# A change to a kernel

A Trainium2 kernel in raw Bass. Each change is traced through the code before it is run; then its result is given, and at the end why.

## The inputs

From the reference program:

~~~python
kernel_name = 'mk_adaln_d1_jaxref_r4_22f9aa'
~~~

The reference program's inputs, by name, type and shape:

~~~text
L0_attn_x: float32 [2, 1024, 512]
L0_attn_Wq: float32 [512, 512]
L0_attn_Wk: float32 [32, 512]
L0_attn_Wv: float32 [32, 512]
L0_attn_Wo: float32 [512, 512]
L0_attn_w_pre: float32 [512]
L0_attn_w_qn: float32 [32]
L0_attn_w_kn: float32 [32]
L0_ffn_router_weight: float32 [64, 512]
L0_ffn_e_bias: float32 [64]
L0_ffn_w_gate: float32 [64, 512, 176]
L0_ffn_w_up: float32 [64, 512, 176]
L0_ffn_w_down: float32 [64, 176, 512]
L0_ffn_sh_gate: float32 [512, 176]
L0_ffn_sh_up: float32 [512, 176]
L0_ffn_sh_down: float32 [176, 512]
L0_c: float32 [2, 512]
L0_wmod: float32 [512, 3072]
~~~

## The kernel

This version passes the check below. Parts that the changes do not touch are left out, as marked.

~~~python
import concourse.bass as bass
from concourse import mybir
from contextlib import ExitStack
B, S, D = 2, 1024, 512
H, HD = 16, 32
P = 128
NTOK = B * S
TPB = S // P
NT = NTOK // P
CH = 512
TPC = CH // P
QC = S // CH
KC = D // P
GH = 4
NG = H // GH
E, EI, TOPK, GROUPS, TOPG = 64, 176, 8, 8, 4
CAP = 2 * 1024 * TOPK // E
HALVES = CAP // P
NSLOT = E * CAP
ROUTED_SCALE = 2.5
LN_EPS, RMS_EPS = 1e-5, 1e-6
# ... lines 22 to 25 left out
UNITS_B = sum(NG * 2 * TPC * (qc + 1) for qc in range(QC))
PVS_B = UNITS_B // 2
# ... lines 28 to 34 left out
def build_program(nc, x, c_t, wmod, wq_t, wkv_t, wo_t, w_pre, w_qn, w_kn, router_t, e_bias,
                  gate_up, w_down, sh_gate_up, sh_down, consts, masks, tokids, slot_init, out):
    f32, f32r, bf16, i32 = mybir.dt.float32, mybir.dt.float32r, mybir.dt.bfloat16, mybir.dt.int32
    ALU, ACT, AX = mybir.AluOpType, mybir.ActivationFunctionType, mybir.AxisListType
# ... lines 39 to 44 stand in the diff
        def sem(name):
            return ctx.enter_context(nc.semaphore(name))
        def sb(where, name, shape, dt=f32):
# ... lines 48 to 57 stand in the diff
        upper_b = sb(ctx, "upper_b", [P, P], bf16)
        ones_b = sb(ctx, "ones_b", [P, P], bf16)
        ones = sb(ctx, "ones", [P, HD])
        mhalf = sb(ctx, "mhalf", [P, NT + 1])
# ... lines 62 to 69 left out
        att = ExitStack()
        kpad = sb(att, "kpad", [P, GH, S], f32r)
        qs = sb(att, "qs", [P, 2, H, P])
        wq = sb(att, "wq", [P, KC, D])
# ... lines 74 to 76 left out
        qh = sb(att, "qh", [P, H, HD])
        qpT = sb(att, "qpT", [P, NG, P], f32r)
        qk = sb(att, "qk", [P, H + 1, HD])
        t1 = sb(att, "t1", [P, H + 1, HD])
        t2 = sb(att, "t2", [P, H + 1, HD])
        qr = sb(att, "qr", [P, H + 1, HD])
        xn = sb(att, "xn", [P, 2, D])
        hT = sb(att, "hT", [P, 2, KC, P])
# ... lines 85 to 93 stand in the diff
        wpre = sb(pre, "wpre", [P, KC])
        silu_c = sb(pre, "silu_c", [P, KC, B])
        st = sb(pre, "st", [P, NT, 6])
        pre.close()
# ... lines 98 to 129 left out
        qT = sb(att, "qT", [P, H, CH], f32r)
        probs = sb(att, "probs", [P, 2, GH, CH])
        h2 = sb(att, "h2", [P, 2, D])
        h2T = sb(att, "h2T", [P, 2, KC, P])
        kT = sb(att, "kT", [P, S], f32r)
        v_sb = sb(att, "v_sb", [P, TPB, HD])
        oT = sb(att, "oT", [P, QC, NG, CH])
        osq = sb(att, "osq", [P, CH])
        scratch = sb(att, "scratch", [P, CH])
        st2 = sb(att, "st2", [P, 2, 6])
        mv2 = sb(att, "mv2", [P, 2, 2])
        ve2 = sb(att, "ve2", [P, 2])
        rstd2 = sb(att, "rstd2", [P, 2])
        oms = sb(att, "oms", [P, TPC])
        orstd = sb(att, "orstd", [P, QC, TPC])
# ... lines 145 to 151 stand in the diff
        pay = sb(att, "pay", [P, TPB], i32)
        att.close()
        moe = ExitStack()
# ... lines 155 to 181 left out
        fin_acc = sb(fin, "fin_acc", [P, NT // TPC, TPC, D])
        fin.close()
        ps = ctx.enter_context(nc.psum_tensor("ps", [P, 8, 512], f32))
# ... lines 185 to 190 stand in the diff
        erow = con[:, C_EROW:C_TRI]
        tri = con[:, C_TRI:C_TRASH].rearrange("p (a b) -> p a b", b=GROUPS)
        trash = con[:, C_TRASH:NCONST].rearrange("p (t j) -> p t j", j=TOPK)
        s_mod_in = sem("s_mod_in")
        s_rows_in = [sem(f"s_rows_in{k}") for k in range(2)]
        s_small = sem("s_small")
        s_x = sem("s_x")
        s_slot_init = sem("s_slot_init")
        s_init = sem("s_init")
        s_weights = sem("s_weights")
        s_h2_out = [sem(f"s_h2_out{p}") for p in range(2)]
        s_wts, s_wts_out = sem("s_wts"), sem("s_wts_out")
        s_slot = sem("s_slot")
        s_slots_in = sem("s_slots_in")
        s_sh_w = sem("s_sh_w")
        s_wu = [sem(f"s_wu{p}") for p in range(2)]
        s_wd = [sem(f"s_wd{p}") for p in range(2)]
        s_xg = [sem(f"s_xg{p}") for p in range(2)]
        s_eg = [sem(f"s_eg{p}") for p in range(2)]
# ... lines 210 to 217 stand in the diff
             "max", "nmax", "st", "qT"))
        s_sc, s_exp, s_mask, s_pv, s_on, s_sq = (sem("s_" + n) for n in ("sc", "exp", "mask", "pv", "on", "sq"))
        (s_oss, s_oms, s_orstd, s_at, s_atd, s_var2, s_rstd2, s_h2, s_h2t, s_h2T, s_lg, s_ex, s_sel, s_pos,
         s_pay) = (sem("s_" + n) for n in (
             "oss", "oms", "orstd", "at", "atd", "var2", "rstd2", "h2", "h2t", "h2T", "lg", "ex", "sel", "pos",
             "pay"))
        s_T, s_xa, s_xd, s_gu, s_act, s_hidden, s_hh, s_hid, s_dn, s_ya, s_yd = (sem("s_e" + n) for n in (
            "T", "xa", "xd", "gu", "act", "hidden", "hh", "hid", "dn", "ya", "yd"))
        s_guh, s_gul, s_dh, s_dl, s_dp, s_shh, s_shl = (sem("s_" + n) for n in (
            "guh", "gul", "dh", "dl", "dp", "shh", "shl"))
        s_from, s_to, s_fin = sem("s_from"), sem("s_to"), sem("s_fin")
        s_ot = sem("s_ot")
        s_yfree = sem("s_yfree")
        s_step = sem("s_step")
        def hold(eng, semaphore, value):
            eng.wait_ge(semaphore, value)
            eng.sem_inc(s_step, 1)
        def xtile(t):
# ... lines 236 to 241 stand in the diff
        SLOTTED = 16 * TPB * TOPK
        block = ctx.enter_context(nc.Block())
        @block.sync
        def _(sp):
            sp.dma_start(ct_s[:, :, :], c_t).then_inc(s_mod_in, 16)
            wv = wmod.rearrange("(c p) n -> p c n", p=P)
            xv = x.rearrange("(t p) n -> p t n", p=P)
            sp.dma_start(wmod_s[:, :, 0:2 * D], wv[:, :, 0:2 * D]).then_inc(s_mod_in, 16)
            for c in range(4):
                sp.dma_start(xres[:, 4 * c:4 * c + 4, :], xv[:, 4 * c:4 * c + 4, :]).then_inc(s_x, 16)
            for k in range(2):
# ... lines 253 to 258 stand in the diff
                         zeros[:, 0:D + E].unsqueeze(1).to_broadcast([P, EXTRA // P, D + E])).then_inc(s_init, 16)
            sp.dma_start(acc_dram.rearrange("(t p) n -> p t n", p=P),
                         zeros[:, 0:D].unsqueeze(1).to_broadcast([P, (NTOK + EXTRA) // P, D])).then_inc(s_init, 16)
            with sp.Fori(0, B) as b:
                with sp.Fori(0, TPC) as ii:
                    t = b * TPB + ii
                    sp.wait_ge(s_h2, t + 1)
                    sp.dma_start(h2_dram[ds(t * P, P), 0:D], h2[:, 0, :]).then_inc(s_h2_out[0], 16)
                for ii in range(TPC):
                    t = b * TPB + (TPC + ii)
                    sp.wait_ge(s_h2, t + 1)
                    sp.dma_start(h2_dram[ds(t * P, P), 0:D], h2[:, ii % 2, :]).then_inc(s_h2_out[ii % 2], 16)
                sp.wait_ge(s_wts, b + 1)
                sp.dma_start(h2_dram[ds(b * S, S), D:D + E].rearrange("(t p) e -> p t e", p=P), wts[:, :, :])\
                  .then_inc(s_wts_out, 16)
            sp.wait_ge(s_lg, NT)
            sp.dma_start(sh_gu[:, :, :], sh_gate_up).then_inc(s_sh_w, 16)
# ... lines 276 to 297 left out
            with sp.Fori(0, E // 2 - 1) as i:
                for p in range(2):
# ... lines 300 to 302 left out
                    sp.wait_ge(s_dl, e + 1)
                    sp.wait_ge(s_dp, e + 1)
                    load_down(e + 2, p)
            sp.wait_ge(s_added, 16 * HALVES * E)
            av = acc_dram[0:NTOK, :].rearrange("(t p) n -> p t n", p=P)
            for c in range(NT // TPC):
                sp.dma_start(fin_acc[:, c, :, :], av[:, TPC * c:TPC * c + TPC, :]).then_inc(s_fin_in[c], 16)
            sp.wait_ge(s_out, 16 * (NT // TPC))
        @block.gpsimd
        def _(pool):
            def inv_sqrt(dst, src, n):
                return pool.tensor_tensor(dst, src, mhalf[:, 0:n], ALU.pow)
            def fill_slots(ii):
                for j in range(TOPK):
                    pool.indirect_dma_start(
                        out=slot_dram, out_offset=bass.IndirectOffsetOnAxis(ap=idx8[:, ii, j:j + 1], axis=0),
                        in_=pay[:, ii:ii + 1], in_offset=None).then_inc(s_slot, 16)
# ... lines 320 to 325 stand in the diff
                inv_sqrt(rr[:, :], ms[:, :], H + 1).then_inc(s_rr, 1)
# ... lines 327 to 366 stand in the diff
            pool.wait_ge(s_pay, B + 1)
            for i in range(TPB):
                fill_slots(i)
            pool.wait_ge(s_slot, SLOTTED * (B + 1))
# ... lines 371 to 373 left out
            pool.wait_ge(s_wts_out, 16 * B)
            pool.wait_ge(s_init, 32)
            def gather(e, q):
                hold(pool, s_xd, e + (NSH - 1))
                pool.tensor_copy(from_ix[q][:, :], slots[:, ds(e * HALVES, HALVES)]).then_inc(s_from, 1)
# ... lines 379 to 415 left out
        def _(act):
# ... lines 417 to 422 left out
            act.dma_start(wkn_s[:, :], w_kn.unsqueeze(0).to_broadcast([P, HD])).then_inc(s_small, 16)
            act.dma_start(wq[:, :, :], wq_t).then_inc(s_weights, 16)
# ... lines 425 to 428 left out
            act.activation(silu_c[:, :, :], ct_s[:, :, :], ACT.Silu).then_inc(s_silu, 1)
            def modulate(b, i):
# ... lines 431 to 433 left out
                for cc in range(KC):
                    last = act.activation(hT[:, i % 2, cc, :], ps[:, 6, cc * P:(cc + 1) * P], ACT.Identity,
                                          bias=mcol[:, 0, cc, ds(b, 1)], scale=mcol[:, 1, cc, ds(b, 1)])
                last.then_inc(s_hT, 1)
            def project(b, i):
                t = b * TPB + i
# ... lines 440 to 452 stand in the diff
                    last = act.activation(kpad[r, j, i * P:i * P + P], ps[r, 7, P:2 * P], ACT.Copy)
                last.then_inc(s_packT, 1)
            def stack(b, i):
                ii = i % TPC
# ... lines 457 to 479 stand in the diff
                act.wait_ge(s_h2t, t + 1)
                act.activation(h2T[:, slot, :, :], ps[:, bank, :].rearrange("p (c t) -> p c t", t=P), ACT.Copy)\
                   .then_inc(s_h2T, 1)
            with act.Fori(0, B) as b:
                hold(act, s_wts_out, b * 16)
                modulate(b, 0)
                modulate(b, 1)
                project(b, 0)
# ... lines 488 to 501 stand in the diff
                hold(act, s_lg, (b + 1) * TPB)
                act.activation(ex[:, :, :], ps[:, 7, :].rearrange("p (t e) -> p t e", e=E), ACT.Exp,
                               scale=-1.0).then_inc(s_ex, 1)
            flat = "p a n -> p (a n)"
            def rows_hi(n, p):
                hold(act, s_gu, n + 1)
                act.wait_ge(s_T, n + 3)
                act.activation(x_hi[p][:, :, :].rearrange(flat), pair(0).rearrange(flat), ACT.Copy).then_inc(s_xa, 1)
# ... lines 510 to 540 left out
            def step(n, p):
# ... lines 542 to 574 left out
        def _(pe):
            pe.wait_ge(s_silu, 1)
            for m in range(2):
                for cc in range(KC):
                    for k in range(KC):
                        col = (m * KC + cc) * B
# ... lines 581 to 598 stand in the diff
            pe.sem_inc(s_pv, 2)
            def turn_x(b, i):
                t = b * TPB + i
                pe.wait_ge(s_hT, t)
# ... lines 603 to 606 left out
            def project(b, i, step):
                t = b * TPB + i
                cc = step % KC
# ... lines 610 to 616 stand in the diff
                    if step == 2 * KC - 1:
                        last.then_inc(s_q, 1)
            def pack(b, i):
# ... lines 620 to 704 stand in the diff
                for g in range(NG):
                    last = pe.matmul(ps[:, bank, :], rows_t[:, g, :], wo[:, g, :], start=(g == 0), stop=(g == NG - 1))
                last.then_inc(s_at, 1)
            def turn(t, bank, slot):
# ... lines 709 to 726 left out
            def count(b):
                pe.wait_ge(s_sel, b + 1)
                for i in range(TPB):
                    dst = ps[:, 7, i * E:(i + 1) * E]
# ... lines 731 to 735 left out
            with pe.Fori(0, B) as b:
                turn_x(b, 0)
                turn_x(b, 1)
                pe.wait_ge(s_pay, b + 1)
                for step in range(2 * KC):
                    project(b, 0, step)
                turn_x(b, 2)
                pe.wait_ge(s_qk, b * TPB + 1)
# ... lines 744 to 758 stand in the diff
            pe.sem_inc(s_T, 2)
            pe.sem_inc(s_gu, 2)
            pe.sem_inc(s_dn, 2)
# ... lines 762 to 770 left out
            def up(n, p, w_hi, w_lo):
# ... lines 772 to 777 left out
                def products(to, k):
                    dst, col, wide = to
# ... lines 780 to 838 left out
        def _(dve):
# ... lines 840 to 849 left out
            dve.tensor_copy(bias_b[:, :], mask_s[:, 0:P])
            dve.tensor_copy(upper_b[:, :], mask_s[:, P:2 * P])
            dve.drain()
            dve.memset(ks[:, 3 * HD:3 * HD + 2], 1.0)
# ... lines 854 to 863 stand in the diff
            dve.tensor_scalar(mcol[:, 1, :, :], cols[:, 1, :, :], 1.0, None, ALU.add).then_inc(s_modv, 1)
            dve.wait_ge(s_x, 64)
            for t in range(NT):
                dve.bn_stats(st[:, t, :], xres[:, t, :])
            dve.memset(pay[:, :], 0)
            dve.tensor_scalar(idx8[:, :, :], trash, -1.0, None, ALU.add).then_inc(s_pay, 1)
            dve.drain()
            for t in range(NT):
# ... lines 872 to 901 stand in the diff
                t = b * TPB + i
                dve.tensor_scalar(xn[:, i % 2, :], xtile(t), mv[:, ds(t, 1), 0], rstd[:, ds(t, 1)],
                                  ALU.subtract, ALU.mult).then_inc(s_xn, 1)
            def rotate(b, i):
                t = b * TPB + i
                half = HD // 2
                shape = [P, H + 1, half]
                dve.drain()
                dve.wait_ge(s_qk, t + 1)
# ... lines 911 to 913 left out
                dve.tensor_tensor(t2[:, :, half:HD], qk[:, :, 0:half],
                                  sin[:, i, half:HD].unsqueeze(1).to_broadcast(shape), ALU.mult).then_inc(s_rope, 1)
# ... lines 916 to 923 left out
            def split(b, i):
                t = b * TPB + i
                q_parts = qs[:, i % 2, :, :]
# ... lines 927 to 934 left out
                dve.wait_ge(s_pack, t)
# ... lines 936 to 942 left out
                dve.tensor_tensor(ks[:, HD:2 * HD].bitcast(f32r), t1[:, H, :], ks[:, 0:HD], ALU.subtract)\
                   .then_inc(s_parts, 1)
            def row_max(b, i):
                t = b * TPB + i
# ... lines 947 to 988 stand in the diff
                                         ALU.mult, ALU.mult).then_inc(s_atd, 1)
                dve.drain()
                xt = xtile(t)
                dve.tensor_tensor(xt, xt, scratch[:, :], ALU.add)
                dve.drain()
                dve.bn_stats(st2[:, slot, :], xt)
                dve.drain()
                dve.bn_aggr(mv2[:, slot, :], st2[:, slot, :])
                dve.drain()
                dve.tensor_scalar(ve2[:, slot:slot + 1], mv2[:, slot, 1:2], LN_EPS, None, ALU.add).then_inc(s_var2, 1)
            def shift(b, qc, ii, slot):
                t = b * TPB + (ii + qc * TPC)
                row = h2[:, slot, :]
                dve.wait_ge(s_rstd2, t + 1)
                dve.wait_ge(s_init, 32)
                dve.wait_ge(s_h2_out[slot], (b * STORED[slot] + (ii if qc == 0 else TPC * (1 - slot) + ii // 2)) * 16)
                dve.wait_ge(s_h2t, b * TPB + (ii if qc == 0 else TPC + max(ii - 1, 0)))
                dve.tensor_scalar(row, xtile(t), mv2[:, slot, 0:1], rstd2[:, slot:slot + 1], ALU.subtract, ALU.mult)
                dve.drain()
                dve.tensor_tensor(row, row, rows(b, cscale), ALU.mult)
                dve.drain()
                dve.tensor_tensor(row, row, rows(b, sbias), ALU.add).then_inc(s_h2, 1)
            def route(b):
# ... lines 1012 to 1095 left out
                dve.scalar_tensor_tensor(idx8[:, :, :], key8[:, :, :], -1.0, miss8[:, :, :], ALU.add, ALU.add)\
                   .then_inc(s_pay, 1)
            dve.wait_ge(s_rstd, 1)
            with dve.Fori(0, B) as b:
                normalise(b, 0)
                normalise(b, 1)
                rotate(b, 0)
                normalise(b, 2)
                for i in range(TPB):
# ... lines 1105 to 1114 stand in the diff
                        residual(b, 1, ii + 1, OUT_BANKS[ii + 1], (ii + 1) % 2)
                    shift(b, 1, ii, ii % 2)
                route(b)
# ... lines 1118 to 1121 left out
            dve.sem_inc(s_hidden, 2)
            flat = "p a n -> p (a n)"
# ... lines 1124 to 1126 left out
            def rows_lo(n, p):
                dve.wait_ge(s_xa, n + 1)
                lo_part(x_lo[p], pair(0), x_hi[p]).then_inc(s_xd, 1)
# ... lines 1130 to 1152 left out
            def step(n, p, expert=None):
# ... lines 1154 to 1212 left out
def shape_constants(np):
# ... lines 1214 to 1230 left out
    slot = (NTOK + (np.arange(E * HALVES) % HALVES)[None, :] * P + p[:, None]).astype(np.int32)
    return con, masks, tokid, slot
def kernel(**inputs):
# ... lines 1234 to 1238 left out
    con, masks, tokid, slot = shape_constants(np)
# ... lines 1240 to 1269 left out
~~~

## The check

Each version is built for the chip and then run in the instruction-level simulator with its race detector on. The run must end, and the outputs must be finite and agree with the reference within bounds. A version can fail by a data race, a semaphore race, a deadlock, NaN or inf, wrong values, a read of memory that it has not written, or a refusal by the build. The simulator fills memory that was never written with NaN and refuses most reads of bytes that still belong to an earlier tile.

## Change 1, to the kernel above

~~~diff
--- before.py
+++ after.py
@@ -39,6 +39,7 @@
     ds = bass.ds
     h2_dram = nc.dram_tensor("h2_dram", [NTOK + EXTRA, D + E], f32).ap()
     acc_dram = nc.dram_tensor("acc_dram", [NTOK + EXTRA, D], f32).ap()
+    rows_dram = nc.dram_tensor("rows_dram", [B, 4 * D], f32).ap()
     slot_dram = nc.dram_tensor("slot_dram", [NSLOT + TPB * TOPK * P, 1], i32).ap()
     ctx = ExitStack()
     with ctx:
@@ -48,10 +49,7 @@
             return where.enter_context(nc.sbuf_tensor(name, shape, dt))
         xres = sb(ctx, "xres", [P, NT, D])
         con = sb(ctx, "con", [P, NCONST])
-        ga = sb(ctx, "ga", [P, B, D])
-        sbias = sb(ctx, "sbias", [P, B, D])
-        cscale = sb(ctx, "cscale", [P, B, D])
-        gb = sb(ctx, "gb", [P, B, D])
+        mods = sb(ctx, "mods", [P, 4, B, D])
         mcol = sb(ctx, "mcol", [P, 2, KC, B])
         ident_b = sb(ctx, "ident_b", [P, P], bf16)
         bias_b = sb(ctx, "bias_b", [P, P], bf16)
@@ -85,9 +83,9 @@
         pre = ExitStack()
         wmod_s = sb(pre, "wmod_s", [P, KC, 6 * D])
         ct_s = sb(pre, "ct_s", [P, KC, B])
-        csb = sb(pre, "csb", [P, KC, B, P])
-        gate_t = sb(pre, "gate_t", [P, D])
-        gate_a = sb(pre, "gate_a", [P, D])
+        gate_t = sb(pre, "gate_t", [B, D])
+        gate_a = sb(pre, "gate_a", [B, D])
+        mod_rows = sb(pre, "mod_rows", [B, 4, D])
         mask_s = sb(pre, "mask_s", [P, 2 * P])
         wqn_s = sb(pre, "wqn_s", [P, HD])
         wkn_s = sb(pre, "wkn_s", [P, HD])
@@ -145,7 +143,7 @@
         ssq = sb(att, "ssq", [P, H + 1])
         ms = sb(att, "ms", [P, H + 1])
         rr = sb(att, "rr", [P, H + 1])
-        nmax = sb(att, "nmax", [P, H])
+        nmax = sb(att, "nmax", [P, 2, H])
         seen = sb(att, "seen", [P, E])
         seen_b = sb(att, "seen_b", [P, E], bf16)
         idx8 = sb(att, "idx8", [P, TPB, TOPK], i32)
@@ -185,6 +183,7 @@
         def pair(n):
             return ps[:, 2 * n:2 * n + 2, :]
         o_tile = qh[:, :, :].rearrange("p (g j) d -> p g (j d)", j=GH)
+        ga, sbias, cscale, gb = (mods[:, n, :, :] for n in range(4))
         ident = con[:, C_ID:C_ID + P]
         cos = con[:, C_COS:C_SIN].rearrange("p (t d) -> p t d", d=HD)
         sin = con[:, C_SIN:C_EROW].rearrange("p (t d) -> p t d", d=HD)
@@ -210,8 +209,9 @@
         s_added = sem("s_added")
         s_fin_in = [sem(f"s_fin_in{c}") for c in range(NT // TPC)]
         s_out = sem("s_out")
-        s_silu, s_csb, s_mod, s_modv, s_ready = (sem(n) for n in ("s_silu", "s_csb", "s_mod", "s_modv", "s_ready"))
+        s_silu, s_mod, s_modv, s_ready = (sem(n) for n in ("s_silu", "s_mod", "s_modv", "s_ready"))
         s_zero = sem("s_zero")
+        s_rows, s_rows_out, s_gates = sem("s_rows"), sem("s_rows_out"), sem("s_gates")
         (s_var, s_rstd, s_xn, s_xT, s_hT, s_q, s_qk, s_rope, s_ms, s_rr, s_parts, s_pack, s_packT, s_mm,
          s_max, s_nmax, s_st, s_qT) = (sem("s_" + n) for n in (
              "var", "rstd", "xn", "xT", "hT", "q", "qk", "rope", "ms", "rr", "parts", "pack", "packT", "mm",
@@ -236,6 +236,15 @@
             return xres[:, ds(t, 1), :].rearrange("p a n -> p (a n)")
         def rows(b, tile):
             return tile[:, ds(b, 1), :].rearrange("p a n -> p (a n)")
+        BESIDE = (TPC, TPC + 1)
+        KEYS = NG * TPC
+        MAXES = [sum(2 * H if j in BESIDE else H for j in range(i)) for i in range(TPB + 1)]
+        def unit_of(b, qc, g, kt, pr):
+            return b * UNITS_B + qc * (NG * 2 * TPC) + g * (2 * TPC * (qc + 1)) + (2 * kt + pr)
+        def stack_bank(i, q4):
+            return 7 - q4 % 2 if i in BESIDE else 5 + 2 * (q4 % 2)
+        def beside(i, slot):
+            return (i - TPC) * (H // 2) + slot // 2
         AT_PROJECT, AT_TURN, AT_LOGITS = 1, 5, 7
         OUT_BANKS = (4, 6, 2, 3)
         STORED = (TPC + TPC // 2, TPC // 2)
@@ -253,6 +262,12 @@
                 cols = slice((2 + 2 * k) * D, (4 + 2 * k) * D)
                 sp.dma_start(wmod_s[:, :, cols], wv[:, :, cols]).then_inc(s_rows_in[k], 16)
             sp.dma_start(slot_dram[0:NSLOT, :].rearrange("(p s) c -> p (s c)", p=P), slot_init).then_inc(s_slot_init, 16)
+            sp.wait_ge(s_rows, 1)
+            sp.dma_start(rows_dram, mod_rows[:, :, :].rearrange("b n d -> b (n d)")).then_inc(s_rows_out, 16)
+            sp.wait_ge(s_rows_out, 16)
+            for b in range(B):
+                sp.dma_start(mods[:, :, b, :], rows_dram[b, :].rearrange("(n d) -> n d", d=D).unsqueeze(0)
+                             .to_broadcast([P, 4, D])).then_inc(s_gates, 16)
             sp.wait_ge(s_zero, 1)
             zeros = h2[:, :, :].rearrange("p a n -> p (a n)")
             sp.dma_start(h2_dram[NTOK:NTOK + EXTRA, :].rearrange("(t p) n -> p t n", p=P),
@@ -320,6 +335,8 @@
             pool.wait_ge(s_ready, 1)
             pool.wait_ge(s_var, 1)
             inv_sqrt(rstd[:, :], ve[:, :], NT).then_inc(s_rstd, 1)
+            pool.wait_ge(s_rows_out, 16)
+            pool.memset(h2[:, :, :], 0.0).then_inc(s_zero, 1)
             pool.wait_ge(s_slot_init, 16)
             def head_rms(b, i):
                 hold(pool, s_ms, b * TPB + (i + 1))
@@ -327,40 +344,34 @@
             def tile_rstd(t, slot):
                 hold(pool, s_var2, t + 1)
                 inv_sqrt(rstd2[:, slot:slot + 1], ve2[:, slot:slot + 1], 1).then_inc(s_rstd2, 1)
-            def causal(b, qc):
-                kts = TPC * (qc + 1)
-                if qc == 1:
-                    hold(pool, s_pack, (b + 1) * TPB)
-                with pool.Fori(0, NG) as g:
-                    if qc == 1:
-                        hold(pool, s_at, b * TPB + g)
-                        pool.tensor_copy(o_tile[:, :, :], oT[:, 0, :, ds(g * P, P)]).then_inc(s_ot, 1)
-                        tile_rstd(b * TPB + g, 0)
-                    for dd in range(TPC):
-                        kt = TPC * qc + dd
-                        unit = b * UNITS_B + qc * (NG * 2 * TPC) + g * (2 * kts) + 2 * kt
-                        hold(pool, s_exp, unit + 4)
-                        tile = probs[:, kt % 2, :, dd * P:dd * P + P]
-                        pool.affine_select(out=tile, in_=tile, compare_op=ALU.is_ge, fill=0.0, base=0,
-                                           pattern=[[0, GH], [1, P]], channel_multiplier=-1).then_inc(s_mask, 1)
+            def causal(b, qc, g, kt):
+                hold(pool, s_exp, unit_of(b, qc, g, kt, 0) + 4)
+                dd = kt - TPC * qc
+                tile = probs[:, kt % 2, :, dd * P:dd * P + P]
+                pool.affine_select(out=tile, in_=tile, compare_op=ALU.is_ge, fill=0.0, base=0,
+                                   pattern=[[0, GH], [1, P]], channel_multiplier=-1).then_inc(s_mask, 1)
             def row_rms(b, qc):
                 hold(pool, s_oms, b * QC + (qc + 1))
                 inv_sqrt(orstd[:, qc, :], oms[:, :], TPC).then_inc(s_orstd, 1)
             with pool.Fori(0, B) as b:
-                for i in range(TPC + 2):
-                    head_rms(b, i)
-                    if i == 0:
-                        hold(pool, s_pay, b + 1)
-                    if i < TPC:
-                        fill_slots(i)
-                causal(b, 0)
-                row_rms(b, 0)
-                fill_slots(TPC)
-                fill_slots(TPC + 1)
-                for i in range(TPC + 2, TPB):
-                    head_rms(b, i)
+                head_rms(b, 0)
+                hold(pool, s_pay, b + 1)
+                for i in range(TPB):
+                    if i + 1 < TPB:
+                        head_rms(b, i + 1)
+                    if i in BESIDE:
+                        for k in range(beside(i, 0), beside(i, H)):
+                            causal(b, 0, k // TPC, k % TPC)
+                    if i == BESIDE[1]:
+                        row_rms(b, 0)
                     fill_slots(i)
-                causal(b, 1)
+                hold(pool, s_pack, (b + 1) * TPB)
+                with pool.Fori(0, NG) as g:
+                    hold(pool, s_at, b * TPB + g)
+                    pool.tensor_copy(o_tile[:, :, :], oT[:, 0, :, ds(g * P, P)]).then_inc(s_ot, 1)
+                    tile_rstd(b * TPB + g, 0)
+                    for kt in range(TPC, 2 * TPC):
+                        causal(b, 1, g, kt)
                 row_rms(b, 1)
                 for ii in range(TPC):
                     tile_rstd(b * TPB + (TPC + ii), ii % 2)
@@ -440,13 +451,13 @@
                 hold(act, s_rope, t)
                 hold(act, s_on, b * (QC * NG))
                 act.wait_ge(s_q, t + 1)
-                act.activation(qk[:, 0:H, :], ps[:, 4, :].rearrange("p (h d) -> p h d", d=HD), ACT.Copy)
+                act.activation(qk[:, 0:H, :], ps[:, 6 if i - 2 in BESIDE else 4, :].rearrange("p (h d) -> p h d", d=HD), ACT.Copy)
                 act.activation(qk[:, H, :], ps[:, 7, 0:HD], ACT.Copy)
                 act.activation(v_sb[:, i, :], ps[:, 7, HD:2 * HD], ACT.Copy).then_inc(s_qk, 1)
             def pack(b, i):
                 t = b * TPB + i
                 act.wait_ge(s_pack, t + 1)
-                act.activation(qpT[:, :, :], ps[:, 5, :].rearrange("p (g t) -> p g t", t=P), ACT.Copy)
+                act.activation(qpT[:, :, :], ps[:, 6 if i in BESIDE else 5, :].rearrange("p (g t) -> p g t", t=P), ACT.Copy)
                 act.activation(kT[:, i * P:i * P + P], ps[:, 7, 0:P], ACT.Copy)
                 for j in range(GH):
                     r = slice(HD * j, HD * j + HD)
@@ -457,23 +468,24 @@
                 for q4 in range(NG):
                     act.wait_ge(s_st, (b * TPB + i) * NG + q4 + 1)
                     act.activation(qT[:, GH * q4:GH * q4 + GH, ii * P:ii * P + P],
-                                   ps[:, 5 + 2 * (q4 % 2), :].rearrange("p (g t) -> p g t", t=P), ACT.Copy)\
+                                   ps[:, stack_bank(i, q4), :].rearrange("p (g t) -> p g t", t=P), ACT.Copy)\
                        .then_inc(s_qT, 1)
             act.wait_ge(s_modv, 1)
+            act.wait_ge(s_rows_out, 16)
             act.sem_inc(s_exp, 2)
+            def exponentials_of(b, qc, g, kt, buffers):
+                off = max(0, kt - TPC * qc) * P
+                pv = b * PVS_B + qc * (NG * TPC) + g * (TPC * (qc + 1)) + kt
+                hold(act, s_pv, pv + 1)
+                for pr in range(2):
+                    hold(act, s_sc, unit_of(b, qc, g, kt, pr) + 1)
+                    act.activation(probs[:, kt % 2, 2 * pr:2 * pr + 2, off:CH],
+                                   pair(buffers[pr])[:, :, off:CH], ACT.Exp).then_inc(s_exp, 1)
             def exponentials(b, qc):
-                kts = TPC * (qc + 1)
                 with act.Fori(0, NG) as g:
-                    for kt in range(kts):
-                        off = max(0, kt - TPC * qc) * P
-                        pv = b * PVS_B + qc * (NG * TPC) + g * kts + kt
-                        hold(act, s_pv, pv + 1)
-                        for pr in range(2):
-                            unit = b * UNITS_B + qc * (NG * 2 * TPC) + g * (2 * kts) + (2 * kt + pr)
-                            act.wait_ge(s_sc, unit + 1)
-                            act.activation(probs[:, kt % 2, 2 * pr:2 * pr + 2, off:CH],
-                                           pair(pr)[:, :, off:CH], ACT.Exp).then_inc(s_exp, 1)
-                        if qc == 1 and kt == AT_TURN + 1:
+                    for kt in range(TPC * (qc + 1)):
+                        exponentials_of(b, qc, g, kt, (0, 1))
+                        if kt == AT_TURN + 1:
                             rows_T(b * TPB + g, 6, 0, b * TPB + g)
             def rows_T(t, bank, slot, routed):
                 hold(act, s_lg, routed)
@@ -488,14 +500,18 @@
                 modulate(b, 2)
                 project(b, 1)
                 for i in range(TPB):
-                    if i == TPC:
-                        exponentials(b, 0)
                     pack(b, i)
+                    if i in BESIDE:
+                        for k in range(beside(i, 0), beside(i, H)):
+                            exponentials_of(b, 0, k // TPC, k % TPC, (0, 0))
                     if i + 2 < TPB:
                         project(b, i + 2)
                     if i + 3 < TPB:
                         modulate(b, i + 3)
-                    stack(b, i)
+                    if i == BESIDE[1]:
+                        stack(b, i - 1)
+                    if i != BESIDE[0]:
+                        stack(b, i)
                 exponentials(b, 1)
                 for ii in range(TPC):
                     rows_T(b * TPB + (TPC + ii), ii % 2, ii % 2, b * TPB + (TPC + max(ii - 1, 0)))
@@ -581,18 +597,12 @@
                         last = pe.matmul(ps[:, 0, col:col + B], wmod_s[:, k, m * D + cc * P:m * D + (cc + 1) * P],
                                          silu_c[:, k, :], start=(k == 0), stop=(k == KC - 1))
             last.then_inc(s_mod, 1)
-            pe.wait_ge(s_csb, 1)
             for n, m in enumerate((2, 3, 4, 5)):
                 pe.wait_ge(s_rows_in[n // 2], 16)
-                for b in range(B):
-                    u = n * B + b
-                    if u >= 4:
-                        pe.wait_ge(s_modv, u - 2)
-                    for k in range(KC):
-                        last = pe.matmul(ps[:, 1 + u % 4, :], csb[:, k, b, :], wmod_s[:, k, m * D:(m + 1) * D],
-                                         start=(k == 0), stop=(k == KC - 1))
-                    last.then_inc(s_mod, 1)
-            pe.wait_ge(s_modv, 9)
+                for k in range(KC):
+                    last = pe.matmul(ps[0:B, 1 + n, :], silu_c[:, k, :], wmod_s[:, k, m * D:(m + 1) * D],
+                                     start=(k == 0), stop=(k == KC - 1))
+                last.then_inc(s_mod, 1)
             pe.wait_ge(s_small, 112)
             pe.wait_ge(s_weights, 64)
             pe.wait_ge(s_ready, 2)
@@ -610,7 +620,7 @@
                 if step == 0:
                     pe.wait_ge(s_hT, t + 1)
                 if step < KC:
-                    pe.matmul(ps[:, 4, :], hT[:, i % 2, cc, :], wq[:, cc, :], start=(cc == 0), stop=(cc == KC - 1))
+                    pe.matmul(ps[:, 6 if i - 2 in BESIDE else 4, :], hT[:, i % 2, cc, :], wq[:, cc, :], start=(cc == 0), stop=(cc == KC - 1))
                 else:
                     last = pe.matmul(ps[:, 7, 0:2 * HD], hT[:, i % 2, cc, :], wkv[:, cc, :],
                                      start=(cc == 0), stop=(cc == KC - 1))
@@ -620,85 +630,109 @@
                 t = b * TPB + i
                 pe.wait_ge(s_parts, t + 1)
                 pe.wait_ge(s_qk, t + min(2, TPB - i))
-                pe.wait_ge(s_qT, t * NG)
+                pe.wait_ge(s_qT, (t - 1 if i == BESIDE[1] else t) * NG)
+                if i == BESIDE[1]:
+                    pe.wait_ge(s_hT, t + 3)
                 pe.transpose(ps[:, 7, 0:P], ks[:, :], ident)
                 pe.transpose(ps[:, 7, P:2 * P], kh4[:, :, :].rearrange("p j d -> p (j d)"), ident)
                 for g in range(NG):
-                    last = pe.transpose(ps[:, 5, g * P:(g + 1) * P], qh[:, GH * g:GH * g + GH, :].rearrange("p j d -> p (j d)"), ident)
+                    last = pe.transpose(ps[:, 6 if i in BESIDE else 5, g * P:(g + 1) * P],
+                                        qh[:, GH * g:GH * g + GH, :].rearrange("p j d -> p (j d)"), ident)
                 last.then_inc(s_pack, 1)
             def row_max(b, i):
                 t = b * TPB + i
                 pe.wait_ge(s_packT, t + 1)
                 width = (i + 1) * P
                 step = 2 if width <= 512 else 1
+                reduced = b * MAXES[TPB] + MAXES[i]
                 for h in range(H):
                     if i < TPB - 2 and h % 2:
                         project(b, i + 2, h // 2)
-                    buf = h // step
-                    if h % step == 0:
-                        pe.wait_ge(s_max, t * H + max(buf - 1, 0) * step)
-                    flat = pair(buf % 2).rearrange("p a n -> p (a n)")
-                    at = (h % step) * 512
-                    for lo in range(0, width, 512):
-                        hi = min(lo + 512, width)
-                        pe.matmul(flat[:, at + lo:at + hi], qpT[:, h // GH, :], kpad[:, h % GH, lo:hi], start=True,
-                                  stop=(hi < width))
-                    pe.matmul(flat[:, at + width - P:at + width], ident_b[:, :], bias_b[:, :], start=False, stop=True)\
-                      .then_inc(s_mm, 1)
+                    query, heads_k = qpT[:, h // GH, :], kpad[:, h % GH, :]
+                    if i in BESIDE:
+                        pe.wait_ge(s_max, reduced + max(2 * h - 1, 0))
+                        pe.matmul(ps[:, 2, :], query, heads_k[:, 0:512], start=True, stop=True).then_inc(s_mm, 1)
+                        pe.wait_ge(s_max, reduced + 2 * h)
+                        pe.matmul(ps[:, 3, 0:width - 512], query, heads_k[:, 512:width], start=True, stop=False)
+                        last = ps[:, 3, width - P - 512:width - 512]
+                    else:
+                        buf = h // step
+                        if h % step == 0:
+                            pe.wait_ge(s_max, reduced + max(buf - 1, 0) * step)
+                        flat = pair(buf % 2).rearrange("p a n -> p (a n)")
+                        at = (h % step) * 512
+                        for lo in range(0, width, 512):
+                            hi = min(lo + 512, width)
+                            pe.matmul(flat[:, at + lo:at + hi], query, heads_k[:, lo:hi], start=True, stop=(hi < width))
+                        last = flat[:, at + width - P:at + width]
+                    pe.matmul(last, ident_b[:, :], bias_b[:, :], start=False, stop=True).then_inc(s_mm, 1)
+                    if i in BESIDE:
+                        k = beside(i, h)
+                        scores(b, 0, k // TPC, k % TPC, h % 2, 0, 2)
+                        behind = k - 2 + h % 2
+                        if behind >= 0:
+                            (values if h % 2 else sums)(b, 0, behind // TPC, behind % TPC)
             def stack(b, i):
                 t = b * TPB + i
                 pe.wait_ge(s_nmax, t + 1)
                 if i < TPB - 2:
-                    pe.wait_ge(s_qk, t + 3)
+                    pe.wait_ge(s_qk, t + (4 if i == BESIDE[0] else 3))
+                if i == BESIDE[0]:
+                    pe.wait_ge(s_hT, t + 4)
+                if i == BESIDE[1]:
+                    pe.wait_ge(s_qT, t * NG)
                 for q4 in range(NG):
                     if q4 >= 2:
                         pe.wait_ge(s_qT, t * NG + (q4 - 1))
                     for j in range(GH):
-                        last = pe.transpose(ps[:, 5 + 2 * (q4 % 2), j * P:(j + 1) * P], qs[:, i % 2, GH * q4 + j, :], ident)
+                        last = pe.transpose(ps[:, stack_bank(i, q4), j * P:(j + 1) * P], qs[:, i % 2, GH * q4 + j, :], ident)
                     last.then_inc(s_st, 1)
-            def attend(b, qc):
-                kts = TPC * (qc + 1)
-                hold(pe, s_qT, (b * TPB + (qc + 1) * TPC) * NG)
-                def scores(g, kt):
-                    off = max(0, kt - TPC * qc) * P
-                    for pr in range(2):
-                        unit = b * UNITS_B + qc * (NG * 2 * TPC) + g * (2 * kts) + (2 * kt + pr)
-                        hold(pe, s_exp, unit + 1)
-                        for jj in range(2):
-                            last = pe.matmul(ps[:, 2 * pr + jj, off:CH], kT[:, kt * P:kt * P + P],
-                                             qT[:, ds(g * GH + (2 * pr + jj), 1), off:CH], start=True, stop=True)
-                        last.then_inc(s_sc, 1)
-                def values(g, kt):
-                    off = max(0, kt - TPC * qc) * P
-                    unit = b * UNITS_B + qc * (NG * 2 * TPC) + g * (2 * kts) + 2 * kt
-                    if kt == 0:
-                        pe.wait_ge(s_on, b * (QC * NG) + qc * NG + g)
-                    if kt >= TPC * qc:
-                        pe.wait_ge(s_mask, b * (QC * NG * TPC) + qc * (NG * TPC) + g * TPC + (kt - TPC * qc + 1))
-                    else:
-                        pe.wait_ge(s_exp, unit + 4)
-                    for bank, left in ((4, v_sb[:, kt, :]), (5, ones[:, :])):
-                        for j in range(GH):
-                            last = pe.matmul(ps[HD * j:HD * j + HD, bank, off:CH], left, probs[:, kt % 2, j, off:CH],
-                                             start=(kt == 0), stop=(kt == kts - 1))
-                    last.then_inc(s_pv, 1)
+            def scores(b, qc, g, kt, pr, buffer, free):
+                off = max(0, kt - TPC * qc) * P
+                hold(pe, s_exp, unit_of(b, qc, g, kt, pr) + free)
+                for jj in range(2):
+                    last = pe.matmul(ps[:, 2 * buffer + jj, off:CH], kT[:, kt * P:kt * P + P],
+                                     qT[:, ds(g * GH + (2 * pr + jj), 1), off:CH], start=True, stop=True)
+                last.then_inc(s_sc, 1)
+            def accumulate(qc, kt, bank, left):
+                off = max(0, kt - TPC * qc) * P
+                for j in range(GH):
+                    last = pe.matmul(ps[HD * j:HD * j + HD, bank, off:CH], left, probs[:, kt % 2, j, off:CH],
+                                     start=(kt == 0), stop=(kt == TPC * (qc + 1) - 1))
+                return last
+            def values(b, qc, g, kt):
+                if kt == 0:
+                    pe.wait_ge(s_on, b * (QC * NG) + qc * NG + g)
+                if kt >= TPC * qc:
+                    pe.wait_ge(s_mask, b * (QC * NG * TPC) + qc * (NG * TPC) + g * TPC + (kt - TPC * qc + 1))
+                else:
+                    pe.wait_ge(s_exp, unit_of(b, qc, g, kt, 0) + 4)
+                accumulate(qc, kt, 4, v_sb[:, kt, :])
+            def sums(b, qc, g, kt):
+                accumulate(qc, kt, 5, ones[:, :]).then_inc(s_pv, 1)
+            def attend(b):
+                kts = 2 * TPC
+                hold(pe, s_qT, (b + 1) * (TPB * NG))
                 with pe.Fori(0, NG) as g:
                     for kt in range(kts):
-                        scores(g, kt)
+                        for pr in range(2):
+                            scores(b, 1, g, kt, pr, pr, 1)
                         if kt:
-                            values(g, kt - 1)
-                        if qc == 1 and kt == AT_PROJECT:
+                            values(b, 1, g, kt - 1)
+                            sums(b, 1, g, kt - 1)
+                        if kt == AT_PROJECT:
                             pe.wait_ge(s_ot, b * NG + (g + 1))
                             out_project(o_tile, 6)
-                        if qc == 1 and kt == AT_TURN:
+                        if kt == AT_TURN:
                             turn(b * TPB + g, 6, 0)
-                        if qc == 1 and kt == AT_LOGITS:
+                        if kt == AT_LOGITS:
                             logits(b * TPB + g, g, 0)
-                    values(g, kts - 1)
+                    values(b, 1, g, kts - 1)
+                    sums(b, 1, g, kts - 1)
             def square_sums(b, qc):
                 pe.wait_ge(s_sq, b * (QC * NG) + (qc + 1) * NG)
                 for ii in range(TPC):
-                    last = pe.matmul(ps[:, 6 - qc, ii:ii + 1], osq[:, ii * P:ii * P + P], ones[:, 0:1],
+                    last = pe.matmul(ps[:, 5 * qc, ii:ii + 1], osq[:, ii * P:ii * P + P], ones[:, 0:1],
                                      start=True, stop=True)
                 last.then_inc(s_oss, 1)
             def out_project(rows_t, bank):
@@ -744,15 +778,22 @@
                 for step in range(2 * KC):
                     project(b, 1, step)
                 for i in range(TPB):
-                    if i == TPC:
-                        attend(b, 0)
-                        square_sums(b, 0)
                     pack(b, i)
                     row_max(b, i)
                     if i + 3 < TPB:
+                        if i in BESIDE:
+                            pe.wait_ge(s_qk, b * TPB + (i + 3))
                         turn_x(b, i + 3)
-                    stack(b, i)
-                attend(b, 1)
+                    if i == BESIDE[1]:
+                        sums(b, 0, NG - 1, TPC - 2)
+                        values(b, 0, NG - 1, TPC - 1)
+                        sums(b, 0, NG - 1, TPC - 1)
+                        stack(b, i - 1)
+                    if i != BESIDE[0]:
+                        stack(b, i)
+                    if i == BESIDE[1]:
+                        square_sums(b, 0)
+                attend(b)
                 square_sums(b, 1)
                 finish_chunk(b)
                 count(b)
@@ -854,10 +895,6 @@
             dve.scalar_tensor_tensor(wkq[:, :], wqn_s[:, :], float(HD) ** -0.5, wkn_s[:, :], ALU.mult, ALU.mult)
             dve.drain()
             dve.sem_inc(s_ready, 1)
-            dve.wait_ge(s_silu, 1)
-            for k in range(KC):
-                last = dve.tensor_copy(csb[:, k, :, :], silu_c[:, k, :].unsqueeze(2).to_broadcast([P, B, P]))
-            last.then_inc(s_csb, 1)
             dve.wait_ge(s_mod, 1)
             cols = ps[:, 0, 0:2 * KC * B].rearrange("p (m c b) -> p m c b", m=2, c=KC)
             dve.tensor_copy(mcol[:, 0, :, :], cols[:, 0, :, :])
@@ -872,30 +909,27 @@
                 dve.bn_aggr(mv[:, t, :], st[:, t, :])
             dve.drain()
             dve.tensor_scalar(ve[:, :], mv[:, :, 1], LN_EPS, None, ALU.add).then_inc(s_var, 1)
-            for n, dst in enumerate((ga, sbias, cscale, gb)):
-                for b in range(B):
-                    u = n * B + b
-                    dve.wait_ge(s_mod, u + 2)
-                    src = ps[:, 1 + u % 4, :]
-                    if dst is sbias:
-                        dve.tensor_copy(dst[:, b, :], src).then_inc(s_modv, 1)
-                    elif dst is cscale:
-                        dve.tensor_scalar(dst[:, b, :], src, 1.0, None, ALU.add).then_inc(s_modv, 1)
-                    else:
-                        dve.drain()
-                        dve.tensor_scalar(gate_t[:, :], src, 0.0, 0.5, ALU.is_ge, ALU.subtract)
-                        dve.drain()
-                        dve.scalar_tensor_tensor(gate_a[:, :], gate_t[:, :], 2.0, src, ALU.mult, ALU.mult)\
-                           .then_inc(s_modv, 1)
-                        dve.drain()
-                        dve.tensor_scalar(gate_a[:, :], gate_a[:, :], 0.25, 2.0, ALU.max, ALU.mult)
-                        dve.drain()
-                        dve.tensor_tensor(dst[:, b, :], gate_t[:, :], gate_a[:, :], ALU.mult)
             dve.wait_ge(s_weights, 64)
             for cc in range(KC):
                 dve.tensor_scalar(wo[:, cc, :], wo[:, cc, :], wpre[:, cc:cc + 1], None, ALU.mult)
-            dve.memset(h2[:, :, :], 0.0).then_inc(s_zero, 1)
+            for n in range(4):
+                dve.wait_ge(s_mod, n + 2)
+                src, dst = ps[0:B, 1 + n, :], mod_rows[:, n, :]
+                if n == 1:
+                    dve.tensor_copy(dst, src)
+                elif n == 2:
+                    dve.tensor_scalar(dst, src, 1.0, None, ALU.add)
+                else:
+                    dve.drain()
+                    dve.tensor_scalar(gate_t[:, :], src, 0.0, 0.5, ALU.is_ge, ALU.subtract)
+                    dve.drain()
+                    dve.scalar_tensor_tensor(gate_a[:, :], gate_t[:, :], 2.0, src, ALU.mult, ALU.mult)
+                    dve.drain()
+                    dve.tensor_scalar(gate_a[:, :], gate_a[:, :], 0.25, 2.0, ALU.max, ALU.mult)
+                    dve.drain()
+                    dve.tensor_tensor(dst, gate_t[:, :], gate_a[:, :], ALU.mult)
             dve.drain()
+            dve.sem_inc(s_rows, 1)
             dve.sem_inc(s_ready, 1)
             def normalise(b, i):
                 dve.wait_ge(s_xT, b * TPB + max(i - 1, 0))
@@ -947,42 +981,54 @@
                 q_parts = qs[:, i % 2, :, :]
                 width = (i + 1) * P
                 step = 2 if width <= 512 else 1
+                reduced = b * MAXES[TPB] + MAXES[i]
                 for h in range(0, H, step):
                     if h == 12 and i + 3 < TPB:
                         normalise(b, i + 3)
-                    dve.wait_ge(s_mm, t * H + (h + step))
-                    buf = pair(h // step % 2)
-                    scores = buf[:, :, 0:width] if step == 2 else buf.rearrange("p a n -> p (a n)")[:, 0:width]
-                    dve.tensor_reduce(nmax[:, h:h + step], scores, AX.X, ALU.max, negate=True).then_inc(s_max, step)
-                dve.drain()
-                dve.tensor_copy(q_parts[:, :, 3 * HD].bitcast(f32r), nmax[:, :])
-                dve.drain()
-                dve.tensor_tensor(q_parts[:, :, 3 * HD + 1].bitcast(f32r), nmax[:, :], q_parts[:, :, 3 * HD],
+                    if i in BESIDE:
+                        k = beside(i, h) - 2
+                        if h % 2 and k >= 0 and k % TPC == TPC - 1:
+                            divide(b, 0, k // TPC)
+                        for half, n in enumerate((512, width - 512)):
+                            dve.wait_ge(s_mm, reduced + (2 * h + half + 1))
+                            dve.tensor_reduce(nmax[:, half, h:h + 1], ps[:, 2 + half, 0:n], AX.X, ALU.max, negate=True)\
+                               .then_inc(s_max, 1)
+                    else:
+                        dve.wait_ge(s_mm, reduced + (h + step))
+                        buf = pair(h // step % 2)
+                        scores = buf[:, :, 0:width] if step == 2 else buf.rearrange("p a n -> p (a n)")[:, 0:width]
+                        dve.tensor_reduce(nmax[:, 0, h:h + step], scores, AX.X, ALU.max, negate=True).then_inc(s_max, step)
+                dve.drain()
+                if i in BESIDE:
+                    dve.tensor_tensor(nmax[:, 0, :], nmax[:, 0, :], nmax[:, 1, :], ALU.min)
+                    dve.drain()
+                dve.tensor_copy(q_parts[:, :, 3 * HD].bitcast(f32r), nmax[:, 0, :])
+                dve.drain()
+                dve.tensor_tensor(q_parts[:, :, 3 * HD + 1].bitcast(f32r), nmax[:, 0, :], q_parts[:, :, 3 * HD],
                                   ALU.subtract).then_inc(s_nmax, 1)
-            def divide(b, qc):
-                kts = TPC * (qc + 1)
+            def begin_squares(b, qc):
                 dve.wait_ge(s_oss, b * QC + qc)
                 dve.memset(osq[:, :], 0.0)
                 dve.drain()
-                with dve.Fori(0, NG) as g:
-                    if qc == 1:
-                        residual(b, 0, g, 6, 0)
-                        shift(b, 0, g, 0)
-                    dve.wait_ge(s_pv, b * PVS_B + qc * (NG * TPC) + g * kts + (kts + 2))
-                    dve.reciprocal(scratch[:, :], ps[:, 5, :])
-                    dve.drain()
-                    row = oT[:, qc, ds(g, 1), :].rearrange("p a n -> p (a n)")
-                    dve.tensor_tensor(row, ps[:, 4, :], scratch[:, :], ALU.mult).then_inc(s_on, 1)
-                    dve.drain()
-                    dve.tensor_tensor(scratch[:, :], row, row, ALU.mult)
-                    dve.drain()
-                    dve.tensor_tensor(osq[:, :], osq[:, :], scratch[:, :], ALU.add).then_inc(s_sq, 1)
-                    dve.drain()
+            def divide(b, qc, g):
+                kts = TPC * (qc + 1)
+                dve.wait_ge(s_pv, b * PVS_B + qc * (NG * TPC) + g * kts + (kts + 2))
+                dve.reciprocal(scratch[:, :], ps[:, 5, :])
+                dve.drain()
+                row = oT[:, qc, ds(g, 1), :].rearrange("p a n -> p (a n)")
+                dve.tensor_tensor(row, ps[:, 4, :], scratch[:, :], ALU.mult).then_inc(s_on, 1)
+                dve.drain()
+                dve.tensor_tensor(scratch[:, :], row, row, ALU.mult)
+                dve.drain()
+                dve.tensor_tensor(osq[:, :], osq[:, :], scratch[:, :], ALU.add).then_inc(s_sq, 1)
+                dve.drain()
+            def mean_square(b, qc):
                 dve.wait_ge(s_oss, b * QC + (qc + 1))
-                dve.tensor_scalar(oms[:, :], ps[:, 6 - qc, 0:TPC], 1.0 / D, RMS_EPS, ALU.mult, ALU.add)\
+                dve.tensor_scalar(oms[:, :], ps[:, 5 * qc, 0:TPC], 1.0 / D, RMS_EPS, ALU.mult, ALU.add)\
                    .then_inc(s_oms, 1)
             def residual(b, qc, ii, bank, slot):
                 t = b * TPB + (ii + qc * TPC)
+                dve.wait_ge(s_gates, 32)
                 dve.wait_ge(s_orstd, b * QC + (qc + 1))
                 dve.wait_ge(s_at, t + 1)
                 dve.scalar_tensor_tensor(scratch[:, :], ps[:, bank, :], orstd[:, qc, ds(ii, 1)], rows(b, ga),
@@ -1105,10 +1151,18 @@
                     split(b, i)
                     if i + 1 < TPB:
                         rotate(b, i + 1)
-                    if i == TPC:
-                        divide(b, 0)
+                    if i == BESIDE[0]:
+                        begin_squares(b, 0)
                     row_max(b, i)
-                divide(b, 1)
+                    if i == BESIDE[1]:
+                        divide(b, 0, NG - 1)
+                        mean_square(b, 0)
+                begin_squares(b, 1)
+                with dve.Fori(0, NG) as g:
+                    residual(b, 0, g, 6, 0)
+                    shift(b, 0, g, 0)
+                    divide(b, 1, g)
+                mean_square(b, 1)
                 residual(b, 1, 0, OUT_BANKS[0], 0)
                 for ii in range(TPC):
                     if ii + 1 < TPC:
~~~

### Trace

1. Hunks in order.
- `rows_dram` [2, 2048] is added in DRAM.
- `ga`, `sbias`, `cscale`, `gb` become slices of `mods` [P,4,B,D].
- In `pre`, `csb` goes, the gates shrink to two partitions, and `mod_rows` is added. `nmax` becomes [P,2,H].
- `s_csb` goes; `s_rows`, `s_rows_out`, `s_gates` arrive. New helpers are `BESIDE`=(4,5), `MAXES`, `unit_of`, `stack_bank`, `beside`.
- SP stores `mod_rows`, then broadcasts it into `mods`.
- Pool clears `h2`; its mask work moves beside tiles 4 and 5.
- ACT moves q evacuation to bank 6 and the qc=0 exponentials beside tiles 4 and 5.
- PE writes modulation rows in banks 1-4, then interleaves qc=0 attention with `row_max` of tiles 4 and 5. `stack(4)` is deferred, and `square_sums` uses bank 0 or 5.
- DVE makes `mod_rows`, reduces in halves, and has `divide` interleaved.

2. Modulation. PE increments `s_mod` once for the columns and once per n, reaching 5. DVE waits `n + 2` = 2..5. Operands `silu_c[:, k, :]` [128,2] and `wmod_s` [128,512] give [2,512], one bank, at partition 0. Every n writes `mod_rows[:, n, :]`, and drains stand between the dependent gate ops. Each gate op has one PSUM tensor input. `dve.drain()` precedes `s_rows`. The removed `s_modv` waits protected a reused bank ring; four distinct banks replace it, and `pe.wait_ge(s_ready, 2)` keeps later PSUM work behind the DVE reads.

3. Does the DMA chain order? SP waits `s_rows`, stores, waits `s_rows_out` 16, then loads twice; `s_gates` totals 32, and `residual` waits for all 32. The Trainium skill's DMA page asks for exactly such a completion wait before a dependent DMA. Shapes are [P,4,512] on both sides. `shift` follows `residual` on DVE. Users of `gb` are in left-out lines.

4. Does `pre` overlap something live? In bytes from the start of `pre`: `wmod_s` 0-49152, `ct_s` to 49184, gates to 53280, `mod_rows` to 61472, `mask_s` to 62496, small tiles beyond. Over it: `qT` and `probs` to 49152, `h2` to 53248, `h2T` to 57344, `kT` to 61440, `v_sb` to 62464, then `oT`. Pool's `h2` memset comes after `s_rows_out`, hence after the gate ops and Silu. ACT writes `kT`, `v_sb`, `h2T` only after `act.wait_ge(s_rows_out, 16)`. `oT` over `silu_c` is written by DVE after `s_mod` 5. `shift` waits `s_init` 32, after the zero DMAs. The start cannot cycle: no input of `s_rows` waits for `s_zero` in the printed lines. `att` extends past `pre`, so the growth is the 64 bytes of `nmax`.

5. Counters. `MAXES` = 0,16,32,48,64,96,128,144,160. Tiles 4 and 5 give 32 increments each to `s_mm` and `s_max`. At h=0 of tile 4 PE waits `s_max` 64, so tile 3 is reduced. At h=10 bank 2 waits 64+19 (half 0 of h=9) and bank 3 waits 64+20. At h=15 they are 64+29 and 64+30. DVE waits `2 * h + half + 1`. Widths 640 and 768 put 128 and 256 columns in bank 3, with masks at 0 and 128. Negated maxima combine by `ALU.min`, with drains around it. Correct.

6. Single score buffer, banks 0-1. Unit u waits `s_exp` u+2; with 2 preset, u exponentials are done. For k, PE issues scores(k,0), sums(k-2), scores(k,1), values(k-1). ACT waits `s_pv` k+1: preset 2 plus k-1 sums, meaning sums(k-2), issued before scores(k,1) needs exp(k,0). First k=0: presets suffice. Middle k=8 crosses into tile 5: sums(6) follows values(6) of k=7. Last k=15: sums(13) gives 16, then sums(14), values(15), sums(15) follow explicitly.

7. Masks. Pool's k-th mask waits `s_exp` 2k+4, both exponentials. values(k-1) waits `s_mask` k. Batch total is 16+16=32, as the `QC * NG * TPC` base assumes. Pool reaches mask 0 after `head_rms` 5, fed by `rotate(5)` before DVE `row_max(4)`. Mask 8 stands behind `head_rms` 6, fed by `rotate(6)` before `row_max(5)`. ACT `project(6)` needs `s_rope` 6, already given. There is no cycle.

8. Can `divide` deadlock? For g=0, k-2=3 at h=11 of tile 4. DVE waits `s_pv` 6, sums(3), issued by PE at h=10 without needing an h=11 reduce. PE at h=11 needs `s_max` up to 64+22, already reduced. values(4) then waits `s_on` 1, which DVE gives before its h=11 reduce. g=1 lands at tile 5 h=3 (`s_pv` 10), g=2 at h=11, g=3 after the loop (`s_pv` 18). Bank 4 is overwritten only behind `s_on`, bank 5 after that.

9. Banks 4-7 around tile 4. `pack(4)` waits `s_qk` 6 and `s_qT` 16. Bank 4 (project 5), bank 5 (stack 3) and bank 7 are free. Bank 6: ACT does `modulate(6)` before `stack(3)`, and its queue is FIFO, so `s_qT` covers it. `project(6)` writes banks 6/7 after `s_packT`. `turn_x(7)` waits `s_qk` 7. `pack(5)` waits `s_hT` 8 and `s_qk` 7. `project(7)` follows `s_packT` 6. All closed by named waits.

10. Deferred stacks. `stack(4)` waits `s_qk` 8 and `s_hT` 8, freeing banks 7 and 6; `stack(5)` waits `s_qT` 20. ACT does pack 5, exponentials 8-15, project 7, stack 4, stack 5: the same order. `qT` columns 0-127 are rewritten only after `s_st`, behind every qc=0 score on PE.

11. Is `qs` slot 0 overwritten early? `split(6)` waits `s_pack` 6, which is `pack(5)`, before `stack(4)` reads slot 0. However, DVE first runs `mean_square(b, 0)`, waiting `s_oss` 1; PE gives that in `square_sums(b, 0)`, after `stack(4)` and `stack(5)`. Closed there. Slot 1: `split(5)` waits `s_st` 16, after `stack(3)`. `rotate(6)` comes before `stack(4)`, but its printed writes are `t2`; its other lines are left out.

12. Bank 0 for the sums: exponentials are finished, since values(15) waited the last mask. `square_sums` waits `s_sq` 4. PE reuses bank 0 in `row_max(6)`, behind `s_packT` 7, `pack(6)`, `s_parts` 7, which DVE issues after reading in `mean_square`. `pack(6)` to bank 5 follows divide 3 by the same path. `row_max(6)` waits `s_max` 128. For qc=1, bank 5 waits `s_sq` 8.

13. `attend`: `s_qT` 32 per batch; free=1 with two buffers; units 32..95, `s_pv` base 16. `out_project` in bank 6 follows stack evacuation. `o_tile` copying waits `s_pack` 8. `osq` is cleared behind `s_oss` and drained. For batch 1, `v_sb` is guarded by `hold(act, s_on, 8)`, and `UNITS_B` 96 and `PVS_B` 48 match the increments.

14. Weighing. No fault was followed to a failure. The riskiest new access is `split(6)` overwriting `qs` slot 0 against deferred `stack(4)`, closed by `dve.wait_ge(s_oss, b * QC + (qc + 1))` in `mean_square`. Residual doubt lies in left-out lines and the density of bank sharing. The forecast is a pass.

Verdict before the run: it passes the check (chance of passing: 84 in 100).

### Result

The version passed the check.

## Why change 1 passed

A near version failed with a data race:

~~~text
PsumBankConflict: PSUM bank conflict (core 0): PE WRITE(ps) and the earlier Activation READ(ps) both use PSUM bank 7, partitions 0-31, and nothing orders them: the earlier instruction is Activation instruction #152 and engine PE is only synchronized with Activation instructions through #149.
Prior Instruction I-1749 : ACT Activation out=[dt.float32@v_sb_set+224:[[256, 128], [1, 32]]] in=[dt.float32@ps_set+3616:[[4096, 128], [1, 32]], 0, 1, 0] func=ActivationFunctionType.Copy  update:S[s_qk]++1
[cut]
~~~

From that version to this one:

~~~diff
--- before.py
+++ after.py
@@ -677,5 +677,5 @@
                 pe.wait_ge(s_nmax, t + 1)
                 if i < TPB - 2:
-                    pe.wait_ge(s_qk, t + 3)
+                    pe.wait_ge(s_qk, t + (4 if i == BESIDE[0] else 3))
                 if i == BESIDE[0]:
                     pe.wait_ge(s_hT, t + 4)
~~~

The delicate place is the deferred `stack(b, i - 1)` for tile 4. `stack_bank(4, 0)` is 7, and PE runs this stack only after `row_max` of tile 5 has issued `project(7)`, which also writes bank 7. ACT empties that bank in its `project(7)`, whose last copy, into `v_sb[:, i, :]`, raises `s_qk` to 8 in batch 0. The line that keeps it right is `pe.wait_ge(s_qk, t + (4 if i == BESIDE[0] else 3))`: 4 + 4 = 8.

The near version waited for `t + 3` = 7, which ACT's `project(6)` already gives. Its `s_hT` wait for 8 does not help, since ACT does `modulate(7)` before `project(7)`. The message's earlier access is the copy to `v_sb_set+224` (7 * 32, so tile 7) from `ps_set+3616` (7 * 512 + 32), which carries `s_qk`. ACT is known only through #149, three instructions before #152, and `project` is three activations. The PE write is not named; it is likely the first `stack(4)` transpose. `stack(5)` already waits for 5 + 3 = 8.

The rule comes from the message and from the PSUM page of the Trainium skill: two engines on one bank and quadrant must be ordered.

On a chip. No chip run of this version is shown, and a pass in the simulator leaves that open.

The trace in hindsight. The forecast was right. Step 10 decided it: "`stack(4)` waits `s_qk` 8 and `s_hT` 8, freeing banks 7 and 6", which is the guard that the near version lacked. Step 14 ranked `qs` slot 0 as riskiest; that access is closed as stated, and `split` itself also waits `s_st` before it writes the slot. One detail is false and harmless: step 2 gives each gate op one PSUM tensor input, but the last two of the four gate ops read only SBUF. Recounted and agreeing: `MAXES`, the `s_max` waits 83 and 84 at h=10, the `s_pv` waits 6, 10, 14 and 18, unit range 32..95, and the byte table. Step 4 assumed that `pre` and `qT` start at one address, though the lines between are left out. Step 3 leaves users of `gb`, and step 11 part of `rotate`, to unseen lines. The pass settles these doubts for the simulator only.

To carry over. When a PSUM write is moved later past another tile's work, recount each wait threshold against the last evacuation of the same bank that must now come before it. A count that fitted the old position can be one short.
